# Two layers: diagonal recurrence, ternary feed-forward, masked mixing, low-rank feed-forward

A Trainium2 kernel in raw Bass, and a series of changes to it. Each change is traced through the code, then its result is given.

The kernel takes 1024 tokens of width 512 in two blocks of 512, each held as four 128-token tiles of `X`. `build_order` makes one list of steps, and the tensor, activation, vector and Pool engines each walk that list and run their own part of every step. The sync engine streams weights through the six slots of `stage`, reloading a slot only after a semaphore shows that the slot's previous cast has been consumed. `place_psum` walks the same list and gives the matmul results outside the narrow chain state a bank and a turn: a ring of six banks, plus the two that hold that state until the chains are done. Counting semaphores order the engines: `full[bank]` announces a finished result, and `released` names the count that frees the bank for its next tenant.

## The inputs

The reference program's inputs, by name, type and shape:

~~~text
L0_attn_x: float32 [4, 256, 512]
L0_attn_Win: float32 [64, 512]
L0_attn_bin: float32 [64]
L0_attn_ln1_w: float32 [4, 64]
L0_attn_ln1_b: float32 [4, 64]
L0_attn_phz_re: float32 [4, 64]
L0_attn_phz_im: float32 [4, 64]
L0_attn_lc_re: float32 [4, 64]
L0_attn_lc_im: float32 [4, 64]
L0_attn_sc_lin: float32 [4, 64]
L0_attn_ln2_w: float32 [4, 64]
L0_attn_ln2_b: float32 [4, 64]
L0_attn_W1: float32 [4, 256, 64]
L0_attn_b1: float32 [4, 256]
L0_attn_W2: float32 [4, 64, 256]
L0_attn_b2: float32 [4, 64]
L0_attn_lnl_w: float32 [64]
L0_attn_lnl_b: float32 [64]
L0_attn_Wout: float32 [512, 64]
L0_attn_bout: float32 [512]
L0_ffn_gate_t: int32 [1792, 512]
L0_ffn_up_t: int32 [1792, 512]
L0_ffn_down_t: int32 [512, 1792]
L0_ffn_gate_s: float32 [1792]
L0_ffn_up_s: float32 [1792]
L0_ffn_down_s: float32 [512]
L1_attn_mask: int32 [512, 512]
L1_attn_weight: float32 [512, 512]
L1_attn_bias: float32 [512]
L1_ffn_U1: float32 [512, 128]
L1_ffn_V1: float32 [128, 2752]
L1_ffn_U2: float32 [1376, 128]
L1_ffn_V2: float32 [128, 512]
L1_ffn_b1: float32 [2752]
L1_ffn_b2: float32 [512]
~~~

## The kernel

This version passes the check below. Parts that the changes do not touch are left out, as marked.

~~~python
from contextlib import ExitStack
import concourse.bass as bass
from concourse import mybir
F32 = mybir.dt.float32
F32R = mybir.dt.float32r
F16 = mybir.dt.float16
I32 = mybir.dt.int32
ALU = mybir.AluOpType
ACT = mybir.ActivationFunctionType
AX = mybir.AxisListType
P = 128
NTOK, D = 1024, 512
NBLK = 2
BT = NTOK // NBLK
TPB = BT // P
KT = D // P
SEQ = 256
SPB = BT // SEQ
DEPTH, DIM, DFF = 4, 64, 256
FH = DFF // P
FF = 1792
FT = FF // P
INTER, RANK = 1376, 128
IT = -(-INTER // P)
MB = 32
EPS = 1e-5
SEED = 1597463007.0
NSTAGE = 6
RING = 6
DPIECES = 4
EARLY = (("ident", P), ("sign", 1), ("gate_s", FT), ("up_s", FT), ("re", DEPTH), ("im", DEPTH),
# ... lines 32 to 34 left out
LATE = (("win", KT * DIM), ("w2", DEPTH * FH * DIM), ("twoeye", DIM), ("blockones", P))
def columns(parts):
    at, n = {}, 0
    for name, width in parts:
        at[name] = n
        n += width
    return at, n
EARLY_AT, N_EARLY = columns(EARLY)
LATE_AT, N_LATE = columns(LATE)
def chunks_of(total):
    return [(c, min(c + D, total)) for c in range(0, total, D)]
V1_CHUNKS = chunks_of(2 * INTER)
U2_CHUNKS = chunks_of(IT * RANK)
def build_order():
    def ln_big(layer, b):
        return ([("stats", layer, b, t) for t in range(TPB)] + [("root", layer, b, 0, TPB)]
                + [("norm", layer, b, t) for t in range(TPB)])
    def chain(b):
        jobs = [(0, [("win", b), ("ln", b)]), (LN_SLOTS, [("scale", b)])]
        for l in range(DEPTH):
            jobs += [(1, [("t1", b, l)]), (1, [("scan", b, l)]), (SCAN_SLOTS, [("z", b, l), ("ln", b)]),
                     (LN_SLOTS, [("scale", b)]), (1, [("t3", b, l)]), (1, [("low", b)]), (LOW_SLOTS, [("w1", b, l)]),
                     (ACT_SLOTS, [("w2", b, l), ("ln", b)]), (LN_SLOTS, [("scale", b)])]
        jobs += [(1, [("tf", b)]), (1, [("low", b)]), (LOW_SLOTS, [("wo", b, 0), ("wo", b, 1)]),
                 (1, [("wo", b, 2), ("wo", b, 3)])]
        return jobs
# ... lines 61 to 75 left out
    for i in range(POOL_GROWTHS, GROWTHS):
        after[2 * (i - POOL_GROWTHS) + 1].append(("grow", i))
    after[2 * (GROWTHS - POOL_GROWTHS)].append(("lower",))
    for t in range(TPB):
        after[int(CHAIN_START[0]) + 1 + t].append(("xt", 1, t))
    after[12].append(("xbias", 0))
    after[16].append(("xbias", 1))
    for i in range(DEPTH * DFF // D):
        after[3 + i].append(("cast", "W1", i))
    after[20].append(("cast", "Wout", 0))
    last = {}
    for b in range(NBLK):
        s = CHAIN_START[b]
        for distance, job in chain(b):
            s += distance
            after[int(s)] += job
        last[b] = int(s)
    for k in range(KT):
        after[first_b - 6 + k].append(("cast", "mask", k))
    after[first_b - 1].append(("maskones",))
    after[first_b + 1].append(("cast", "U1", 0))
    for i in range(len(V1_CHUNKS)):
        after[up_at(1, 2 * i + 1) + 1].append(("cast", "V1", i))
    for i in range(len(U2_CHUNKS)):
        after[up_at(1, FT - 1) + 1 + i].append(("cast", "U2", i))
    for k in range(KT):
        after[min(last[1] + 1 + k, n_slots - 1)].append(("cast", "w", k))
    order = [("seed",)]
    for t in range(TPB):
        order += [("stats", 0, 0, t), ("root", 0, 0, t, 1)]
        if t:
            order.append(("norm", 0, 0, t - 1))
        if t > 1:
            order.append(("cast", ("gate", "up")[t - 2], 0))
    order += [("norm", 0, 0, TPB - 1)]
    for t in range(TPB):
        order += [("xt", 0, t), ("first", t)]
    order += [("cast", k, 1) for k in ("gate", "up")]
    order += [("grow", i) for i in range(POOL_GROWTHS - 2)] + ln_big(0, 1)
    order += [("grow", i) for i in range(POOL_GROWTHS - 2, POOL_GROWTHS)] + [("rows",)]
    ln1 = ln_big(1, 0)
    ln1_at = max(last[0], first_b - 1)
    for s in range(n_slots):
        order += slots[s] + after[s]
        k = s - ln1_at
        if 1 <= k <= 3:
            order += ln1[3 * (k - 1):3 * k]
        elif 4 <= k < 4 + TPB:
            order.append(("yt", 0, k - 4))
        if s - first_b - 2 * FT >= DPIECES and (s - first_b - 2 * FT) % DPIECES == 1:
            order.append(("stats", 1, 1, (s - first_b - 2 * FT) // DPIECES - 1))
    assert ln1_at + 4 + TPB <= n_slots and last[1] < n_slots
    order += [("u1", 0), ("stats", 1, 1, TPB - 1), ("cast", "V2", 0)]
    ln1 = ln_big(1, 1)[TPB:]
    for i in range(IT):
        order.append(("hidden", 0, i))
        if i < len(ln1):
            order.append(ln1[i])
        elif i < len(ln1) + TPB:
            order.append(("yt", 1, i - len(ln1)))
    order += [("attn", 0, 0), ("hidden_end", 0), ("attn", 0, 1), ("zcopy", 0), ("ybias", 0)]
    order += [("u1", 1), ("out", 0, 0), ("out", 0, 1), ("attn", 0, 2), ("out", 0, 2), ("attn", 0, 3),
              ("out", 0, 3)]
    order += [("hidden", 1, i) for i in range(IT)]
    order += [("attn", 1, 0), ("ybias", 1), ("hidden_end", 1), ("attn", 1, 1), ("zcopy", 1)]
    order += [("out", 1, 0), ("out", 1, 1), ("attn", 1, 2), ("out", 1, 2), ("attn", 1, 3), ("out", 1, 3)]
    return order
CHAIN_START = (1.0, 6.0)
LN_SLOTS, SCAN_SLOTS, LOW_SLOTS, ACT_SLOTS = 2.0, 2.0, 0.6, 1.6
POOL_GROWTHS = 6
GROWTHS = SEQ.bit_length() - 1
def place_psum(order):
    where, turns, n = {}, [0] * (RING + 2), 0
    open_bank = None
    def take(key, bank=None):
        nonlocal n
        if bank is None:
            n += n % RING == open_bank
            bank = n % RING
            n += 1
        turns[bank] += 1
        where[key] = (bank, turns[bank])
    for f in ("gate", "up"):
        take((f, 0, 0))
    for step in order:
        kind = step[0]
        if step[1:] == (0, 0) and kind in ("gate", "up"):
            continue
        if kind in ("xt", "yt", "t1", "t3", "tf", "wo", "maskones", "gate", "up", "u1"):
            take(step)
        elif kind == "down":
            key = ("down", *step[1:3])
            if step[3] == 0:
                take(key)
            open_bank = where[key][0] if step[3] < DPIECES - 1 else None
        elif kind == "w1":
            for half in range(FH):
                take((*step, half))
        elif kind == "hidden":
            take(("hgate", *step[1:]))
            take(("hup", *step[1:]))
        elif kind == "attn":
            take(step, RING + 1 if step[2] == 0 else None)
        elif kind == "hidden_end":
            take(("zsum", step[1]), RING)
    return where
def two_layers(nc: bass.Bass, x, gate, up, down, mask, weight, v1, u2, u1, v2, params, params2, wide64,
               rows, rows64, out):
    order = build_order()
    psum_at = place_psum(order)
    casts = [s[1:] for s in order if s[0] == "cast"]
    ternary = [c for c in casts if c[0] in ("gate", "up", "down")]
    general = [c for c in casts if c[0] in ("U1", "V1", "U2", "w", "V2", "W1", "Wout")]
    source = {"gate": gate, "up": up, "down": down, "mask": mask, "w": weight}
    with ExitStack() as ctx:
        def sb(name, shape, dt=F32, at=ctx):
            return at.enter_context(nc.sbuf_tensor(name, shape, dt))
        def sem(name):
            return ctx.enter_context(nc.semaphore(name))
        def overlay(first, second):
            size = lambda group: sum(w * (2 if dt == F16 else 4) for _, w, dt in group)
            small, large = sorted((first, second), key=size)
            with ExitStack() as s:
                tiles = {n: s.enter_context(nc.sbuf_tensor(n, [P, w], dt)) for n, w, dt in small}
            tiles |= {n: ctx.enter_context(nc.sbuf_tensor(n, [P, w], dt)) for n, w, dt in large}
            return tiles
        X = sb("X", [P, NTOK // P, D])
        XN = sb("XN", [P, TPB, D])
        stage = sb("stage", [P, NSTAGE, D], I32)
        early, late = sb("early", [P, N_EARLY]), sb("late", [P, N_LATE])
        W1h, W1l = sb("W1h", [P, DEPTH * DFF], F32R), sb("W1l", [DIM, DEPTH * DFF], F32R)
        Wouth, Woutl = sb("Wouth", [P, D], F32R), sb("Woutl", [DIM, D], F32R)
# ... lines 208 to 247 left out
        XT = tile(r0, "XT", KT)
# ... lines 249 to 263 left out
        split = {"U1": (U1h[:], U1l[:]), "V1": (r1["V1h"][:], r1["V1l"][:]),
                 "U2": (r5["U2h"][:], U2l[:]), "V2": (r3["V2h"][:], r3["V2l"][:]),
                 "w": (r4["Wh"][:], r4["Wl"][:]), "W1": (W1h[:], W1l[:]), "Wout": (Wouth[:], Woutl[:])}
        ph, pl, zh, zl = (r3[n][:] for n in ("ph", "pl", "zh", "zl"))
        def col(name, i=0, n=1):
            tile, at = (early, EARLY_AT[name]) if name in EARLY_AT else (late, LATE_AT[name])
            return tile[:, at + i:at + i + n]
        ident, twoeye = col("ident", 0, P), col("twoeye", 0, DIM)
        winT = col("win", 0, KT * DIM).rearrange("p (k d) -> p k d", k=KT)
        w2T = col("w2", 0, DEPTH * FH * DIM).rearrange("p (l h d) -> p l h d", l=DEPTH, h=FH)
        DOWN_S, BOUT, BIAS1, BIAS2 = range(4)
        banks = [ctx.enter_context(nc.psum_tensor(f"bank{i}", [P, D], F32)) for i in range(RING + 2)]
        h = [banks[RING + b][:, 0:TPB * DIM].rearrange("p (t d) -> p t d", t=TPB) for b in range(NBLK)]
        x_in = [sem(f"x_in{t}") for t in range(NTOK // P)]
        prm_in, late_in, bc_in, row64_in = sem("prm_in"), sem("late_in"), sem("bc_in"), sem("row64_in")
        stage_in = [sem(f"stage_in{i}") for i in range(NSTAGE)]
        full = [sem(f"psum_full{i}") for i in range(RING + 2)]
        dve_chain, pool_chain = sem("dve_chain"), sem("pool_chain")
        xn_ready = sem("xn_ready")
        xt_hi, xt_lo = sem("xt_hi"), sem("xt_lo")
        yt_hi, yt_lo = sem("yt_hi"), sem("yt_lo")
        x_biased, y_biased = sem("x_biased"), sem("y_biased")
        codes_ready = sem("codes_ready")
        part_hi, part_lo = sem("part_hi"), sem("part_lo")
        masked = sem("masked")
        mask_on = sem("mask_on")
        silu_ready = sem("silu_ready")
        hid_ready = sem("hid_ready")
        hid_hi, hid_lo = sem("hid_hi"), sem("hid_lo")
        h_full = [sem(f"h_full{b}") for b in range(NBLK)]
        ln_ready = [sem(f"ln_ready{b}") for b in range(NBLK)]
        y_ready = [sem(f"y_ready{b}") for b in range(NBLK)]
        z_ready = [sem(f"z_ready{b}") for b in range(NBLK)]
        ff_ready = [sem(f"ff_ready{b}") for b in range(NBLK)]
        size_ready, rad_ready = sem("size_ready"), sem("rad_ready")
# ... lines 299 to 307 left out
        root_ready = [sem(f"root_ready{i}") for i in range(NBLK + 1)]
        def wait_full(eng, key):
            bank, turn = psum_at[key]
            eng.wait_ge(full[bank], turn)
        def released(key):
            kind, b, *rest = key if len(key) > 1 else (*key, 0)
            at = b * TPB + (rest[0] if rest else 0) + 1
            return {
# ... lines 316 to 321 left out
                "wo": lambda: (wo_added[b], rest[0] + 1),
                "gate": lambda: (silu_ready, unit(b, rest[0]) + 1),
                "up": lambda: (hid_ready, unit(b, rest[0]) + 1),
                "down": lambda: (down_read, at),
                "maskones": lambda: (mask_on, 1),
                "u1": lambda: (p_lo, b + 1),
                "hgate": lambda: (silu_ready, unit1(b, rest[0]) + 1),
                "hup": lambda: (hid_ready, unit1(b, rest[0]) + 1),
# ... lines 330 to 332 left out
        tenant = {v: k for k, v in psum_at.items()}
        def wait_bank(pe, key):
            bank, turn = psum_at[key]
            if turn > 1:
                pe.wait_ge(*released(tenant[bank, turn - 1]))
        def bank_of(key):
            return banks[psum_at[key][0]]
        def full_of(key):
            return full[psum_at[key][0]]
        def landed(eng, cast):
            n = casts.index(cast)
            eng.wait_ge(stage_in[n % NSTAGE], 16 * (n // NSTAGE + 1))
        def slot(cast):
            return casts.index(cast) % NSTAGE
        def chunk_range(kind, i):
            c0, c1 = {"V1": V1_CHUNKS, "U2": U2_CHUNKS}[kind][i] if kind in ("V1", "U2") else \
                (i * D, (i + 1) * D)
            return c0, c1
        def unit(b, f):
            return b * FT + f
        def unit1(b, i):
            return NBLK * FT + b * IT + i
        rows_of = lambda i: min(P, INTER - i * P)
        ln_count = 2 * DEPTH + 1
        def growth(i):
            n = 1 << i
            nth = lambda c: rot[:, :, c:c + 1, n:n + 1].to_broadcast([P, DEPTH, 2, n])
            return rot[:, :, :, 1:n + 1], rot[:, :, :, n + 1:2 * n + 1], rot_t[:, :, :, 0:n], nth
        block = ctx.enter_context(nc.Block())
        @block.sync
        def _(sp):
            sp.dma_start(X[:, 0, :], x[0]).then_inc(x_in[0], 16)
            sp.dma_start(early[:], params).then_inc(prm_in, 16)
            def load(n):
                kind, i = casts[n]
                if n >= NSTAGE:
                    before = casts[n - NSTAGE]
                    if before in ternary:
                        sp.wait_ge(codes_ready, ternary.index(before) + 1)
                    elif before in general:
                        sp.wait_ge(part_lo, general.index(before) + 1)
                    else:
                        sp.wait_ge(masked, before[1] + 1)
                if kind in ("V1", "U2", "W1", "Wout"):
                    c0, c1 = chunk_range(kind, i)
                    at = DEPTH * DFF if kind == "Wout" else 0
                    src = {"V1": v1, "U2": u2}.get(kind, wide64)[:, at + c0:at + c1]
                elif kind in ("U1", "V2"):
                    src, c0, c1 = (u1 if kind == "U1" else v2), 0, D
                else:
                    src, c0, c1 = source[kind][i], 0, D
                dst = stage[:, n % NSTAGE, 0:c1 - c0]
                if kind not in ("gate", "up", "down", "mask"):
                    dst = dst.bitcast(F32)
                sp.dma_start(dst, src).then_inc(stage_in[n % NSTAGE], 16)
            for t in range(1, TPB):
                sp.dma_start(X[:, t, :], x[t]).then_inc(x_in[t], 16)
                if t < 3:
                    load(t - 1)
            for n in range(2, 4):
                load(n)
            for t in range(TPB, 2 * TPB):
                sp.dma_start(X[:, t, :], x[t]).then_inc(x_in[t], 16)
            sp.dma_start(late[:], params2).then_inc(late_in, 16)
            sp.dma_start(tmp[0:1, 0:(DEPTH + 1) * DIM], rows64).then_inc(row64_in, 16)
            for n in range(4, 12):
                load(n)
            sp.dma_start(bc[:], rows.partition_broadcast(P)).then_inc(bc_in, 16)
            for n in range(12, len(casts)):
                load(n)
            for t in range(NTOK // P):
                sp.wait_ge(out_ready, t + 1)
                sp.dma_start(out[t], X[:, t, :]).then_inc(out_done, 16)
            sp.wait_ge(out_done, 16 * (NTOK // P))
        @block.tensor
        def _(pe):
            def transpose_tile(key, ready, count):
                wait_bank(pe, key)
                pe.wait_ge(ready, count)
                for k in range(KT):
                    mm = pe.transpose(bank_of(key)[:, k * P:(k + 1) * P],
                                      XN[:, key[2], k * P:(k + 1) * P], ident)
                mm.then_inc(full_of(key), 1)
            def three_passes(dst, lhs, rhs, first, last):
                pe.matmul(dst, lhs[0], rhs[0], start=first, stop=False)
                pe.matmul(dst, lhs[0], rhs[1], start=False, stop=False)
                return pe.matmul(dst, lhs[1], rhs[0], start=False, stop=last)
            def low_rank_down(b, i):
                n = unit1(b, i)
                pe.wait_ge(hid_lo, n + 1)
                if i == 0:
                    if b == 0:
                        pe.wait_ge(part_lo, general.index(("U2", 0)) + 1)
                        pe.wait_ge(ln_ready[0], ln_count)
                    else:
                        pe.wait_ge(z_lo, 1)
                if b == 0 and i * RANK // D > 0:
                    pe.wait_ge(part_lo, general.index(("U2", i * RANK // D)) + 1)
                K, c = rows_of(i), slice(i * RANK, (i + 1) * RANK)
                mm = three_passes(banks[RING][:], [w[0:K, c] for w in split["U2"]],
                                  [a[0:K, n % 2, :] for a in (acth, actl)], i == 0, i == IT - 1)
                return mm.then_inc(full[RING] if i == IT - 1 else act_used, 1)
            def add_row(b, i, first):
                for part in (rowh, rowl):
                    pe.matmul(banks[RING + b][:, 0:TPB * DIM], onesr[:],
                              part[0:1, i:i + 1, :].to_broadcast([1, TPB, DIM]),
                              start=first and part is rowh, stop=False, skip_group_check=True)
            def gate_up(key, c, f):
                kind, b = key[0:2]
                for k in range(KT):
                    w = codes[kind][:, f, k * P:(k + 1) * P]
                    pe.matmul(bank_of(key)[:, c], w, xh[b][:, k, c], start=(k == 0), stop=False)
                    mm = pe.matmul(bank_of(key)[:, c], w, xl[b][:, k, c], start=False, stop=(k == KT - 1))
                return mm
            pe.wait_ge(prm_in, 16)
            for step in order:
# ... lines 449 to 452 left out
                elif kind == "win":
                    b = step[1]
                    pe.wait_ge(xt_hi, TPB * (b + 1))
                    pe.wait_ge(late_in, 16)
                    pe.wait_ge(row_ready, 1)
                    add_row(b, DEPTH, True)
# ... lines 459 to 478 left out
                elif kind == "w1":
                    _, b, l = step
                    pe.wait_ge(low_ready[b], l + 1)
                    pe.wait_ge(part_lo, general.index(("W1", ((l + 1) * DFF - 1) // D)) + 1)
                    for half in range(FH):
                        key = (*step, half)
# ... lines 485 to 499 left out
                elif kind == "wo":
                    _, b, t = step
                    wait_bank(pe, step)
                    pe.wait_ge(low_ready[b], DEPTH + 1)
                    pe.wait_ge(part_lo, general.index(("Wout", 0)) + 1)
                    c = slice(t * P, (t + 1) * P)
                    pe.matmul(bank_of(step)[:], xs[b][:, c], Wouth[:], start=True, stop=False)
                    pe.matmul(bank_of(step)[:], xs[b][0:DIM, c], Woutl[:], start=False,
                              stop=True).then_inc(full_of(step), 1)
                elif kind == "first":
                    t = step[1]
                    pe.wait_ge(xt_lo, t + 1)
                    for kind in ("gate", "up"):
                        pe.wait_ge(codes_ready, ternary.index((kind, 0)) + 1)
                        mm = gate_up((kind, 0, 0), slice(t * P, (t + 1) * P), 0)
                        if t == TPB - 1:
                            mm.then_inc(full_of((kind, 0, 0)), 1)
                elif kind in ("gate", "up") and step[1:] != (0, 0):
                    _, b, f = step
                    wait_bank(pe, step)
                    pe.wait_ge(codes_ready, ternary.index((kind, f)) + 1)
                    pe.wait_ge(xt_lo, TPB * (b + 1))
                    gate_up(step, slice(0, BT), f).then_inc(full_of(step), 1)
                elif kind == "down":
                    _, b, t, q = step
                    key = ("down", b, t)
                    if q == 0:
                        wait_bank(pe, key)
                        if t == 0:
                            pe.wait_ge(codes_ready, len(ternary))
                    edges = [FT * i // DPIECES for i in range(DPIECES + 1)]
                    for f in range(edges[q], edges[q + 1]):
                        if t == 0:
                            pe.wait_ge(hid_lo, unit(b, f) + 1)
                        for part in (hidh, hidl):
                            mm = pe.matmul(bank_of(key)[:], part[:, f, t * P:(t + 1) * P],
                                           codes["down"][:, f, :], start=(f == 0 and part is hidh),
                                           stop=(f == FT - 1 and part is hidl))
                    if q == DPIECES - 1:
                        mm.then_inc(full_of(key), 1)
                elif kind == "maskones":
                    wait_bank(pe, step)
                    pe.wait_ge(masked, KT)
                    pe.matmul(bank_of(step)[:, 0:KT * D // MB], col("blockones", 0, P), msum[:],
                              start=True, stop=True).then_inc(full_of(step), 1)
                elif kind == "u1":
                    b = step[1]
                    wait_bank(pe, step)
                    pe.wait_ge(yt_lo, TPB * (b + 1))
                    pe.wait_ge(part_lo, general.index(("U1", 0)) + 1)
                    for k in range(KT):
                        c = slice(k * RANK, (k + 1) * RANK)
# ... lines 552 to 554 left out
                elif kind == "hidden":
# ... lines 556 to 558 left out
                    if b == 0:
                        pe.wait_ge(part_lo, general.index(("V1", (INTER + i * P + rows_of(i) - 1) // D)) + 1)
                    for key, off in ((("hgate", b, i), 0), (("hup", b, i), INTER)):
                        wait_bank(pe, key)
# ... lines 563 to 571 left out
                elif kind == "attn":
                    _, b, t = step
                    wait_bank(pe, step)
                    if b == 0:
                        pe.wait_ge(part_lo, len(general))
                    if (b, t) == (0, 0):
                        pe.wait_ge(ln_ready[1], ln_count)
# ... lines 579 to 590 left out
        def _(act):
            def hidden_hi(n):
                act.wait_ge(hid_ready, n + 1)
                if n < NBLK * FT:
                    if n == FT:
                        wait_full(act, ("down", 0, TPB - 1))
                    act.activation(hidh[:, n % FT, :], hid[:, n % 2, :], ACT.Copy).then_inc(hid_hi, 1)
                else:
                    b, i = divmod(n - NBLK * FT, IT)
                    K = rows_of(i)
                    if i >= 2:
                        act.wait_ge(act_used, b * (IT - 1) + i - 1)
                    act.activation(acth[0:K, n % 2, :], hid[0:K, n % 2, :], ACT.Copy).then_inc(hid_hi, 1)
            act.wait_ge(prm_in, 16)
            for step in order:
                kind = step[0]
                if kind == "xt":
                    _, b, t = step
                    if b == 1 and t == 0:
                        act.wait_ge(h_full[0], 1)
                        act.wait_ge(xt_lo, TPB)
                    wait_full(act, step)
                    src = bank_of(step)[:].rearrange("p (k n) -> p k n", k=KT)
                    c = slice(t * P, (t + 1) * P)
                    act.activation(xh[b][:, :, c], src, ACT.Copy)
                    act.activation(XT[:, :, c], src, ACT.Copy).then_inc(xt_hi, 1)
                elif kind == "seed":
                    act.wait_ge(size_ready, 1)
                    act.activation(rad[:], pz[:, 1, :], ACT.Tanh).then_inc(rad_ready, 1)
                elif kind == "yt":
                    _, b, t = step
                    wait_full(act, step)
                    src = bank_of(step)[:].rearrange("p (k n) -> p k n", k=KT)
                    act.activation(yh[b][:, :, t * P:(t + 1) * P], src, ACT.Copy).then_inc(yt_hi, 1)
                elif kind == "t1":
                    _, b, l = step
                    wait_full(act, step)
                    act.activation(ymini[b], bank_of(step)[:], ACT.Silu, bias=col("ln1_b", l),
                                   scale=col("ln1_w", l)).then_inc(y_ready[b], 1)
                elif kind in ("t3", "tf"):
                    b = step[1]
                    w, c = (col("ln2_w", step[2]), col("ln2_b", step[2])) if kind == "t3" else \
                        (col("lnl_w"), col("lnl_b"))
                    wait_full(act, step)
# ... lines 635 to 656 left out
                elif kind == "u1":
                    wait_full(act, step)
                    act.activation(ph, bank_of(step)[:], ACT.Copy).then_inc(p_hi, 1)
                elif kind == "hidden":
                    _, b, i = step
                    n = unit1(b, i)
                    K = rows_of(i)
# ... lines 664 to 671 left out
                elif kind == "zcopy":
                    wait_full(act, ("zsum", step[1]))
                    act.activation(zh, banks[RING][:], ACT.Copy).then_inc(z_hi, 1)
        @block.vector
        def _(dve):
            counts = {}
            def emit(ins, signal=dve_chain, hold=True):
                counts[id(signal)] = counts.get(id(signal), 0) + 1
                ins.then_inc(signal, 1)
                if hold:
                    dve.wait_ge(signal, counts[id(signal)])
            mini_norms = [0] * NBLK
            lows = [0] * NBLK
            for step in order:
# ... lines 686 to 697 left out
                elif kind == "norm":
                    _, layer, b, t = step
                    n = b * TPB + t
                    dve.wait_ge(root_ready[NBLK], t + 1 if (layer, b) == (0, 0) else
                                TPB + layer * NBLK + b)
                    before = layer * NBLK + b - 1
                    if before >= 0:
                        wait_full(dve, ("yt" if before >= NBLK else "xt", before % NBLK, t))
                    emit(dve.tensor_scalar(XN[:, t, :], X[:, n, :], mv[:, t, 0:1], root[NBLK][:, t:t + 1],
                                           ALU.subtract, ALU.mult), xn_ready)
# ... lines 708 to 729 left out
                elif kind == "rows":
                    n = (DEPTH + 1) * DIM
                    raw = tmp[0:1, 0:n].rearrange("p (l d) -> p l d", d=DIM)
                    dve.wait_ge(row64_in, 16)
                    emit(dve.tensor_copy(rowh[:], raw))
                    emit(dve.tensor_tensor(rowl[:], raw, rowh[:].bitcast(F32), ALU.subtract), hold=False)
# ... lines 736 to 748 left out
                elif kind == "scale":
# ... lines 750 to 753 left out
                    dve.wait_ge(root_ready[b], k + 1)
                    src = cen[:].unsqueeze(2).to_broadcast([P, TPB, 2, DIM])
                    dst = lno[b].rearrange("p t (c d) -> p t c d", c=2)
                    by = root[b][:].unsqueeze(2).unsqueeze(3).to_broadcast([P, TPB, 2, DIM])
                    emit(dve.tensor_tensor(dst, src, by, ALU.mult), ln_ready[b])
                elif kind == "low":
                    b = step[1]
                    lows[b] += 1
                    dve.wait_ge(y_ready[b], 2 * lows[b] if lows[b] <= DEPTH else 2 * DEPTH + 1)
                    emit(dve.tensor_tensor(xs[b][DIM:P, :], ymini[b][DIM:P, :],
                                           xs[b][DIM:P, :].bitcast(F32), ALU.subtract), low_ready[b])
# ... lines 765 to 767 left out
                    u = uscan[b].rearrange("p (s t) -> p s t", s=SPB)
                    turn = rot[:, l, 0, 0:SEQ].unsqueeze(1).to_broadcast([P, SPB, SEQ])
                    if l == 0:
                        dve.wait_ge(rad_ready, 1)
                    dve.wait_ge(y_ready[b], 2 * l + 1)
                    emit(dve.tensor_tensor(y, y, turn, ALU.mult))
                    for s in range(SPB):
                        emit(dve.tensor_tensor_scan(u[:, s, :], rad[:, l:l + 1].to_broadcast([P, SEQ]),
                                                    y[:, s, :], scan0[:, l:l + 1], ALU.mult, ALU.add),
                             hold=s == SPB - 1)
                    emit(dve.scalar_tensor_tensor(out=y, in0=u, scalar=col("scl", l), in1=turn,
                                                  op0=ALU.mult, op1=ALU.mult), z_ready[b])
                elif kind == "cast":
                    _, what, i = step
                    landed(dve, step[1:])
                    c0, c1 = chunk_range(what, i)
                    src = stage[:, slot(step[1:]), 0:c1 - c0]
                    if what in codes:
                        emit(dve.tensor_copy(codes[what][:, i, :], src), codes_ready)
                    elif what == "mask":
                        nb = D // MB
                        emit(dve.tensor_reduce(msum[:, i * nb:(i + 1) * nb],
                                               src.rearrange("p (a n) -> p a n", n=MB), AX.X, ALU.add),
                             masked)
                    else:
                        src = src.bitcast(F32)
                        if what == "V1":
                            wait_full(dve, ("up", 1, 2 * i + 1))
                        if what == "U2":
                            wait_full(dve, ("up", 1, FT - 1))
                        if what == "V2":
                            wait_full(dve, ("down", 1, TPB - 1))
                        if what == "w":
                            if i == 0:
                                wait_full(dve, ("wo", 1, TPB - 1))
                            nb = D // MB
                            on = m01[:, i * nb:(i + 1) * nb].unsqueeze(2).to_broadcast([P, nb, MB])
                            blocks = src.rearrange("p (a n) -> p a n", n=MB)
                            emit(dve.tensor_tensor(blocks, blocks, on, ALU.mult))
                        hi = split[what][0]
                        emit(dve.tensor_copy(hi[:, c0:c1], src), part_hi)
                elif kind == "maskones":
                    wait_full(dve, step)
                    emit(dve.tensor_scalar(m01[:], bank_of(step)[:, 0:KT * D // MB], 0.0, None,
                                           ALU.is_gt), mask_on)
                elif kind == "up":
                    _, b, f = step
                    n = unit(b, f)
# ... lines 816 to 822 left out
                elif kind == "down" and step[3] == DPIECES - 1:
                    _, b, t, _ = step
                    n = b * TPB + t
                    wait_full(dve, ("down", b, t))
                    if n == 0:
                        dve.wait_ge(bc_in, 16)
# ... lines 829 to 842 left out
                elif kind == "hidden":
                    _, b, i = step
                    n = unit1(b, i)
                    K = rows_of(i)
# ... lines 847 to 865 left out
        def _(pool):
            done = [0]
            def link(ins):
                done[0] += 1
                ins.then_inc(pool_chain, 1)
                pool.wait_ge(pool_chain, done[0])
# ... lines 872 to 874 left out
            def inverse_root(i, t=0, n=TPB):
                rooted[i] += 1
                pool.wait_ge(var_ready[i], rooted[i])
                pool.tensor_tensor(root[i][:, t:t + n], var[i][:, t:t + n], powers[:, 0, t:t + n],
                                   ALU.pow).then_inc(root_ready[i], 1)
            for step in order:
# ... lines 881 to 904 left out
                if kind == "grow" and step[1] < POOL_GROWTHS:
# ... lines 906 to 912 left out
                    if step[1] == POOL_GROWTHS - 1:
                        last.then_inc(tables_ready, 1)
                    else:
                        link(last)
# ... lines 917 to 942 left out
                elif kind == "hidden":
                    n = unit1(step[1], step[2])
                    K = rows_of(step[2])
# ... lines 946 to 948 left out
                elif kind == "cast" and step[1:] in general:
# ... lines 950 to 953 left out
                    K = DIM if step[1] in ("W1", "Wout") else P
                    pool.tensor_tensor(lo[0:K, c0:c1], stage[0:K, slot(step[1:]), 0:c1 - c0].bitcast(F32),
                                       hi[0:K, c0:c1].bitcast(F32), ALU.subtract).then_inc(part_lo, 1)
def kernel(**inputs):
# ... lines 958 to 961 left out
    A = {k[8:]: v for k, v in a.items() if k.startswith("L0_attn_")}
    tern = {k[7:]: v for k, v in a.items() if k.startswith("L0_ffn_")}
    low = {k[7:]: v for k, v in a.items() if k.startswith("L1_ffn_")}
    def tiles(m, n):
        return np.ascontiguousarray(m.reshape(n, P).T)
    def both(m):
        return np.concatenate([m.T, m.T])
    def inter(m):
        padded = np.zeros(IT * P, m.dtype)
        padded[:INTER] = m
        return tiles(padded, IT)
# ... lines 973 to 992 left out
    def codes_in(m):
        return m.reshape(FT, P, KT, P).transpose(0, 3, 2, 1).reshape(FT, P, D)
    arrays = {
# ... lines 996 to 1006 left out
        "wide64": np.tile(np.concatenate([A["W1"].transpose(2, 0, 1).reshape(DIM, DEPTH * DFF),
# ... lines 1008 to 1013 left out
    for name, value in arrays.items():
        value = np.ascontiguousarray(value)
        feeds[f"in_{name}"] = value
        args.append(nc.dram_tensor(f"in_{name}", value.shape, mybir.dt.from_np(value.dtype),
                                   kind="ExternalInput").ap())
    out = nc.dram_tensor("out_x", (NTOK // P, P, D), F32, kind="ExternalOutput").ap()
# ... lines 1020 to 1023 left out
~~~

## The check

Each version is built for the chip and then run in the instruction-level simulator with its race detector on. The run must end, and the outputs must be finite and agree with the reference within bounds. A version can fail by a data race (a PSUM bank conflict among them), a semaphore race, a deadlock, NaN or inf, wrong values, a read of memory that it has not written, or a refusal by the build. The simulator fills memory that was never written with NaN and refuses most reads of bytes that still belong to an earlier tile.

## Change 1, to the kernel above

~~~diff
--- before.py
+++ after.py
@@ -144,6 +144,8 @@
 LN_SLOTS, SCAN_SLOTS, LOW_SLOTS, ACT_SLOTS = 2.0, 2.0, 0.6, 1.6
 POOL_GROWTHS = 6
 GROWTHS = SEQ.bit_length() - 1
+def cast_by_act(kind, i):
+    return i == 0 and kind != "down"
 def place_psum(order):
     where, turns, n = {}, [0] * (RING + 2), 0
     open_bank = None
@@ -184,7 +186,8 @@
     order = build_order()
     psum_at = place_psum(order)
     casts = [s[1:] for s in order if s[0] == "cast"]
-    ternary = [c for c in casts if c[0] in ("gate", "up", "down")]
+    ternary = {e: [c for c in casts if c[0] in ("gate", "up", "down") and (cast_by_act(*c) == (e == "act"))]
+               for e in ("act", "dve")}
     general = [c for c in casts if c[0] in ("U1", "V1", "U2", "w", "V2", "W1", "Wout")]
     source = {"gate": gate, "up": up, "down": down, "mask": mask, "w": weight}
     with ExitStack() as ctx:
@@ -283,7 +286,7 @@
         xt_hi, xt_lo = sem("xt_hi"), sem("xt_lo")
         yt_hi, yt_lo = sem("yt_hi"), sem("yt_lo")
         x_biased, y_biased = sem("x_biased"), sem("y_biased")
-        codes_ready = sem("codes_ready")
+        codes_ready = {"act": sem("codes_act"), "dve": sem("codes_dve")}
         part_hi, part_lo = sem("part_hi"), sem("part_lo")
         masked = sem("masked")
         mask_on = sem("mask_on")
@@ -342,6 +345,9 @@
         def landed(eng, cast):
             n = casts.index(cast)
             eng.wait_ge(stage_in[n % NSTAGE], 16 * (n // NSTAGE + 1))
+        def wait_codes(eng, *cast):
+            by = "act" if cast in ternary["act"] else "dve"
+            eng.wait_ge(codes_ready[by], ternary[by].index(cast) + 1)
         def slot(cast):
             return casts.index(cast) % NSTAGE
         def chunk_range(kind, i):
@@ -367,8 +373,8 @@
                 kind, i = casts[n]
                 if n >= NSTAGE:
                     before = casts[n - NSTAGE]
-                    if before in ternary:
-                        sp.wait_ge(codes_ready, ternary.index(before) + 1)
+                    if before[0] in codes:
+                        wait_codes(sp, *before)
                     elif before in general:
                         sp.wait_ge(part_lo, general.index(before) + 1)
                     else:
@@ -387,14 +393,12 @@
                 sp.dma_start(dst, src).then_inc(stage_in[n % NSTAGE], 16)
             for t in range(1, TPB):
                 sp.dma_start(X[:, t, :], x[t]).then_inc(x_in[t], 16)
-                if t < 3:
-                    load(t - 1)
-            for n in range(2, 4):
+            for n in range(4):
                 load(n)
+            sp.dma_start(tmp[0:1, 0:(DEPTH + 1) * DIM], rows64).then_inc(row64_in, 16)
+            sp.dma_start(late[:], params2).then_inc(late_in, 16)
             for t in range(TPB, 2 * TPB):
                 sp.dma_start(X[:, t, :], x[t]).then_inc(x_in[t], 16)
-            sp.dma_start(late[:], params2).then_inc(late_in, 16)
-            sp.dma_start(tmp[0:1, 0:(DEPTH + 1) * DIM], rows64).then_inc(row64_in, 16)
             for n in range(4, 12):
                 load(n)
             sp.dma_start(bc[:], rows.partition_broadcast(P)).then_inc(bc_in, 16)
@@ -510,14 +514,14 @@
                     t = step[1]
                     pe.wait_ge(xt_lo, t + 1)
                     for kind in ("gate", "up"):
-                        pe.wait_ge(codes_ready, ternary.index((kind, 0)) + 1)
+                        wait_codes(pe, kind, 0)
                         mm = gate_up((kind, 0, 0), slice(t * P, (t + 1) * P), 0)
                         if t == TPB - 1:
                             mm.then_inc(full_of((kind, 0, 0)), 1)
                 elif kind in ("gate", "up") and step[1:] != (0, 0):
                     _, b, f = step
                     wait_bank(pe, step)
-                    pe.wait_ge(codes_ready, ternary.index((kind, f)) + 1)
+                    wait_codes(pe, kind, f)
                     pe.wait_ge(xt_lo, TPB * (b + 1))
                     gate_up(step, slice(0, BT), f).then_inc(full_of(step), 1)
                 elif kind == "down":
@@ -526,7 +530,8 @@
                     if q == 0:
                         wait_bank(pe, key)
                         if t == 0:
-                            pe.wait_ge(codes_ready, len(ternary))
+                            for by in codes_ready:
+                                pe.wait_ge(codes_ready[by], len(ternary[by]))
                     edges = [FT * i // DPIECES for i in range(DPIECES + 1)]
                     for f in range(edges[q], edges[q + 1]):
                         if t == 0:
@@ -614,6 +619,11 @@
                     c = slice(t * P, (t + 1) * P)
                     act.activation(xh[b][:, :, c], src, ACT.Copy)
                     act.activation(XT[:, :, c], src, ACT.Copy).then_inc(xt_hi, 1)
+                elif kind == "cast" and step[1:] in ternary["act"]:
+                    _, what, i = step
+                    landed(act, step[1:])
+                    act.activation(codes[what][:, i, :], stage[:, slot(step[1:]), :],
+                                   ACT.Copy).then_inc(codes_ready["act"], 1)
                 elif kind == "seed":
                     act.wait_ge(size_ready, 1)
                     act.activation(rad[:], pz[:, 1, :], ACT.Tanh).then_inc(rad_ready, 1)
@@ -777,13 +787,13 @@
                              hold=s == SPB - 1)
                     emit(dve.scalar_tensor_tensor(out=y, in0=u, scalar=col("scl", l), in1=turn,
                                                   op0=ALU.mult, op1=ALU.mult), z_ready[b])
-                elif kind == "cast":
+                elif kind == "cast" and step[1:] not in ternary["act"]:
                     _, what, i = step
                     landed(dve, step[1:])
                     c0, c1 = chunk_range(what, i)
                     src = stage[:, slot(step[1:]), 0:c1 - c0]
                     if what in codes:
-                        emit(dve.tensor_copy(codes[what][:, i, :], src), codes_ready)
+                        emit(dve.tensor_copy(codes[what][:, i, :], src), codes_ready["dve"])
                     elif what == "mask":
                         nb = D // MB
                         emit(dve.tensor_reduce(msum[:, i * nb:(i + 1) * nb],
~~~

The change moves the index-0 gate and up casts to the activation engine, splits codes_ready into one semaphore per casting engine, and issues the rows64 and params2 loads earlier. Two things are to be checked: whether every wait on codes names the semaphore and count that its casting engine raises, and whether tmp keeps the rows64 data undisturbed from the earlier DMA until the rows step reads it.

`ternary["act"]` keeps the gate and up casts with index 0, in list order: `("gate", 0)`, then `("up", 0)`. The activation engine's new branch runs these two and raises `codes_ready["act"]` to 1 and then 2. The vector branch leaves out exactly these by `step[1:] not in ternary["act"]` and raises `codes_ready["dve"]` once for each other code cast, `("down", 0)` included. `wait_codes` chooses list and semaphore by the same membership, so `first` waits for 1 and 2, and `load(6)` and `load(7)` keep slots 0 and 1 until those casts are done. The first down step of a block waits for the full length of both lists.

The `rows64` DMA fills 320 columns of `tmp`, and rows waits for `row64_in` at 16. The Trainium skill's page "DMA: Bandwidth & Descriptors" says that only the full 16 means all data landed. Loads 0 to 3 lie below `NSTAGE` = 6 and wait for nothing, so sp meets no wait ahead of this DMA in the old place or the new one. The move removes no ordering edge: a write to `tmp` by any engine ahead of rows would have raced with this DMA in the passing kernel too. The same holds for `late`, which `win` guards with `late_in`.

Verdict: it passes the check.

Result: the version passed the check.

## Change 2, on top of change 1

~~~diff
--- before.py
+++ after.py
@@ -101,20 +101,23 @@
     for k in range(KT):
         after[min(last[1] + 1 + k, n_slots - 1)].append(("cast", "w", k))
     order = [("seed",)]
-    for t in range(TPB):
-        order += [("stats", 0, 0, t), ("root", 0, 0, t, 1)]
-        if t:
+    for t in range(TPB + 3):
+        if t < TPB:
+            order += [("stats", 0, 0, t), ("root", 0, 0, t, 1)]
+        if 1 <= t <= TPB:
             order.append(("norm", 0, 0, t - 1))
-        if t > 1:
+        if 2 <= t <= TPB + 1:
+            order.append(("xt", 0, t - 2))
+        if 2 <= t <= 3:
             order.append(("cast", ("gate", "up")[t - 2], 0))
-    order += [("norm", 0, 0, TPB - 1)]
-    for t in range(TPB):
-        order += [("xt", 0, t), ("first", t)]
-    order += [("cast", k, 1) for k in ("gate", "up")]
+        if 3 <= t:
+            order.append(("first", t - 3))
+    order += [("cast", k, 1) for k in ("gate", "up")] + [("rows",)]
     order += [("grow", i) for i in range(POOL_GROWTHS - 2)] + ln_big(0, 1)
-    order += [("grow", i) for i in range(POOL_GROWTHS - 2, POOL_GROWTHS)] + [("rows",)]
+    order += [("grow", i) for i in range(POOL_GROWTHS - 2, POOL_GROWTHS)]
     ln1 = ln_big(1, 0)
     ln1_at = max(last[0], first_b - 1)
+    stats_done = 0
     for s in range(n_slots):
         order += slots[s] + after[s]
         k = s - ln1_at
@@ -122,10 +125,11 @@
             order += ln1[3 * (k - 1):3 * k]
         elif 4 <= k < 4 + TPB:
             order.append(("yt", 0, k - 4))
-        if s - first_b - 2 * FT >= DPIECES and (s - first_b - 2 * FT) % DPIECES == 1:
-            order.append(("stats", 1, 1, (s - first_b - 2 * FT) // DPIECES - 1))
+        if s >= last[1] and first_b + 2 * FT + DPIECES * (stats_done + 1) < s:
+            order.append(("stats", 1, 1, stats_done))
+            stats_done += 1
     assert ln1_at + 4 + TPB <= n_slots and last[1] < n_slots
-    order += [("u1", 0), ("stats", 1, 1, TPB - 1), ("cast", "V2", 0)]
+    order += [("u1", 0)] + [("stats", 1, 1, t) for t in range(stats_done, TPB)] + [("cast", "V2", 0)]
     ln1 = ln_big(1, 1)[TPB:]
     for i in range(IT):
         order.append(("hidden", 0, i))
@@ -140,9 +144,9 @@
     order += [("attn", 1, 0), ("ybias", 1), ("hidden_end", 1), ("attn", 1, 1), ("zcopy", 1)]
     order += [("out", 1, 0), ("out", 1, 1), ("attn", 1, 2), ("out", 1, 2), ("attn", 1, 3), ("out", 1, 3)]
     return order
-CHAIN_START = (1.0, 6.0)
-LN_SLOTS, SCAN_SLOTS, LOW_SLOTS, ACT_SLOTS = 2.0, 2.0, 0.6, 1.6
-POOL_GROWTHS = 6
+CHAIN_START = (3, 12)
+LN_SLOTS, SCAN_SLOTS, LOW_SLOTS, ACT_SLOTS = 2.2, 3.0, 2.0, 2.4
+POOL_GROWTHS = 7
 GROWTHS = SEQ.bit_length() - 1
 def cast_by_act(kind, i):
     return i == 0 and kind != "down"
~~~

The change interleaves the xt and first steps with the opening norms, moves rows earlier, and sets new chain, growth and stats positions. Two things are to be checked: whether the PSUM turns and waits that follow from the new order can all be met by engines walking it in sequence, and whether each stats step (1, 1, t) follows the last update of its X tile.

`place_psum` walks the list that the engines walk. `("gate", 0, 0)` and `("up", 0, 0)` take banks 0 and 1, and the four opening xt steps take banks 2 to 5, all at turn 1, so `wait_bank` adds nothing there. Norm t falls in iteration t + 1, xt t in t + 2, `("first", t)` in t + 3, and both index-0 casts precede `("first", 0)`. Block 0's `win` is in `after[3]`, block 1's xt steps in `after[4]` to `after[7]`, its `win` in `after[12]`. Growth 7 and `lower` are in `after[1]` and `after[2]`, the first scan in `after[7]`. A reused bank waits for a tenant met earlier, and `open_bank` keeps an unfinished down bank out of the ring. These waits all point backward.

Block 1's chain spans 70.4 slots from 12, so its `wo` steps stand in `after[81]` and `after[82]`, and `last[1]` is 82. Stats needs `s >= last[1]` and is appended behind `slots[s] + after[s]`. Tile t also needs an offset past `first_b + 2 * FT` above 4(t + 1), while its down pieces end at 4t + 3. `stats_done` names each tile once, and the rest follow `u1`.

Verdict: it passes the check.

Result: the version passed the check.

## Change 3, on top of change 2

~~~diff
--- before.py
+++ after.py
@@ -377,8 +377,8 @@
                 kind, i = casts[n]
                 if n >= NSTAGE:
                     before = casts[n - NSTAGE]
-                    if before[0] in codes:
-                        wait_codes(sp, *before)
+                    if before in ternary:
+                        sp.wait_ge(codes_ready, ternary.index(before) + 1)
                     elif before in general:
                         sp.wait_ge(part_lo, general.index(before) + 1)
                     else:
~~~

The change makes load guard the reuse of a stage slot by testing before in ternary and waiting on codes_ready directly, in place of wait_codes. Two things are to be checked: whether before in ternary holds for every gate, up and down cast, and whether the semaphore that load then waits on reaches its count without needing a load that sp has yet to issue.

`ternary` is a dict whose keys are "act" and "dve". `before in ternary` therefore compares a tuple such as `("gate", 0)` with two strings and is false for every gate, up and down cast. Such a cast is not in `general` either, so `load` takes the last branch, `sp.wait_ge(masked, before[1] + 1)`. The line that passes the dict `codes_ready` to a wait is never executed.

Loads 0 to 5 issue without a wait, and `stage_in[0]` reaches 16. `load(6)` reuses slot 0 after `("gate", 0)` and waits for `masked` at 1. Only the vector engine's mask casts raise `masked`. The first stands in `after[first_b - 6]`, behind four opening casts and the W1 casts in `after[3]` and `after[4]`, so its cast index is 6 or more.

The vector engine takes its casts in list order. For cast 6, `landed` waits until `stage_in[0]` is 32, and only `load(6)` can add those 16. Sp waits for a mask cast that the vector engine cannot reach, and the vector engine waits for the load that sp holds back.

Verdict: it deadlocks.

Result: the version deadlocked.

~~~text
DeadlockException: Deadlock detected!
simulate(): machine quiescent with 16 timeline(s) still parked — deadlock:
  Core 0: DVE waits for SP, SP waits for DVE.
  Core 0: DVE is stuck at I-2593 (TensorCopy, kernel.py:800): stage_in0 (Sem112) is 16 and must be 
~~~

## Change 4, on top of change 2

~~~diff
--- before.py
+++ after.py
@@ -117,7 +117,6 @@
     order += [("grow", i) for i in range(POOL_GROWTHS - 2, POOL_GROWTHS)]
     ln1 = ln_big(1, 0)
     ln1_at = max(last[0], first_b - 1)
-    stats_done = 0
     for s in range(n_slots):
         order += slots[s] + after[s]
         k = s - ln1_at
@@ -125,11 +124,10 @@
             order += ln1[3 * (k - 1):3 * k]
         elif 4 <= k < 4 + TPB:
             order.append(("yt", 0, k - 4))
-        if s >= last[1] and first_b + 2 * FT + DPIECES * (stats_done + 1) < s:
-            order.append(("stats", 1, 1, stats_done))
-            stats_done += 1
+        if s - first_b - 2 * FT >= DPIECES and (s - first_b - 2 * FT) % DPIECES == 1:
+            order.append(("stats", 1, 1, (s - first_b - 2 * FT) // DPIECES - 1))
     assert ln1_at + 4 + TPB <= n_slots and last[1] < n_slots
-    order += [("u1", 0)] + [("stats", 1, 1, t) for t in range(stats_done, TPB)] + [("cast", "V2", 0)]
+    order += [("u1", 0), ("stats", 1, 1, TPB - 1), ("cast", "V2", 0)]
     ln1 = ln_big(1, 1)[TPB:]
     for i in range(IT):
         order.append(("hidden", 0, i))
~~~

The change places the first three layer-1 stats steps of block 1 at fixed slots after first_b, without reference to last[1], and the fourth after u1. Two things are to be checked: whether each tile's stats step is emitted exactly once before its root step, and whether each follows both the down and the wo work that completes its X tile.

The condition fires where `s - first_b - 2 * FT` is 5, 9 and 13 and names tiles 0, 1 and 2. Offset 17 lies past block 1's 16 down pieces, and tile 3 is emitted after `("u1", 0)`. `ln_big(1, 1)[TPB:]`, which opens with the root step, comes later still. Each tile thus has one stats step ahead of its root.

Tile t's down pieces end at offset 4t + 3, ahead of its stats step. The `wo` side depends on the chain: block 1 starts at 12 and spans 70.4 slots, so `("wo", 1, 0)` and `("wo", 1, 1)` stand in `after[81]`, the other two in `after[82]`. Counting one slot per step, as `s - first_b - 2 * FT` does, block 0's 28 gate and up steps and 16 down pieces put `first_b` at 44. The stats steps then fall at slots 77, 81 and 85.

Tile 1's step is appended behind `after[81]`, and tile 2's is behind its `wo` too. Tile 0's step at 77 precedes `("wo", 1, 0)` by four slots. Its mean and variance describe an unfinished tile, and `norm` applies them to the finished one: tokens 512 to 639 enter layer 1's feed-forward wrongly normalised.

Verdict: it gives wrong values.

Result: the version gave wrong values.

~~~text
output 0 (4, 256, 512): relative error 1.153e-01 (under 2e-2 is asked for); farthest at (2, 30, 498): -1920.6470947265625 for -1349.783203125
~~~
